# A change to a kernel

A Trainium2 kernel in raw Bass. Each change is traced through the code before it is run; then its result is given, and at the end why.

## The inputs

From the reference program:

~~~python
kernel_name = 'mk_adaln_d1_jaxref_r8_2598e1'
~~~

The reference program's inputs, by name, type and shape:

~~~text
L0_attn_x: float32 [16, 256, 256]
L0_attn_w0: float32 [2, 128, 128]
L0_attn_w1: float32 [2, 128, 128]
L0_attn_w2: float32 [2, 128, 128]
L0_attn_W_qkv: float32 [256, 768]
L0_attn_W_lr: float32 [256, 6]
L0_attn_b_lr: float32 [6]
L0_attn_W_proj: float32 [256, 256]
L0_attn_onorm_w: float32 [128]
L0_ffn_gate_w: float32 [64, 256]
L0_ffn_w_gate: float32 [64, 176, 256]
L0_ffn_w_up: float32 [64, 176, 256]
L0_ffn_w_down: float32 [64, 256, 176]
L0_ffn_sh_gate: float32 [352, 256]
L0_ffn_sh_up: float32 [352, 256]
L0_ffn_sh_down: float32 [256, 352]
L0_c: float32 [16, 256]
L0_wmod: float32 [256, 1536]
~~~

## The kernel

This version passes the check below. Parts that the changes do not touch are left out, as marked.

~~~python
from contextlib import ExitStack
import numpy as np
import concourse.bass as bass
from concourse import mybir
F32 = mybir.dt.float32
BF16 = mybir.dt.bfloat16
I32 = mybir.dt.int32
ACT = mybir.ActivationFunctionType
ALU = mybir.AluOpType
AX_X = mybir.AxisListType.X
P = 128
B, L, D = 16, 256, 256
H, HD = 2, 128
KD = D // P
N = B * L
UPB = L // P
NLR = 3 * H
CH = 64
NC = L // CH
BG = 4
NG = B // BG
E, TOPK = 64, 6
F, FS = 176, 352
# ... lines 24 to 31 stand in the diff
ZR = CT // 2
ROWS_KEPT = 10
KEEP = -(-(CAP + BG * L) // P) * P
STRETCH = KEEP + P
BUF_ROWS = E * STRETCH + P
TILES_AHEAD = 8
# ... lines 38 to 43 left out
BIG = float(1 << 17)
# ... lines 45 to 49 left out
    def take(self, name):
        self.taken.append(self.nc.alloc_semaphore(name))
        return self.taken[-1]
# ... lines 53 to 57 left out
    def __init__(self, sems, name, per, step=1, ahead=False):
        self.sem = sems.take(name)
        self.per, self.step, self.off = per, step, per if ahead else 0
# ... lines 61 to 69 left out
        for s, lag in order:
# ... lines 71 to 73 left out
    for it in range(deep):
# ... lines 75 to 77 left out
    for it in range(its, its + deep):
        body(it)
def make_identity(nc, pool, ident, done, value=1.0):
    pool.memset(ident, 0.0).then_inc(done, 1)
    pool.wait_ge(done, 1)
    pool.affine_select(out=ident, in_=ident, compare_op=ALU.not_equal, fill=value, base=0,
                       pattern=[[-1, P]], channel_multiplier=1).then_inc(done, 1)
# ... lines 85 to 88 left out
        sems = ctx.enter_context(PhaseSems(nc))
        def sb(name, shape, dt=F32):
            return ctx.enter_context(nc.sbuf_tensor("q_" + name, shape, dt))
        def ps(name, shape, dt=F32):
            return ctx.enter_context(nc.psum_tensor("q_" + name, shape, dt))
        ident = sb("ident", [P, P])
# ... lines 95 to 107 left out
        hT = sb("hT", [P, 2, KD, UPB, P])
# ... lines 109 to 113 left out
        low = sb("low", [P, TT, NLR])
# ... lines 115 to 118 left out
        psH = ps("psH", [P, 2, KD, UPB, P])
        psQ = ps("psQ", [P, UPB, 1024])
        psT = ps("psT", [P, 1024])
# ... lines 122 to 133 left out
        steps = range(-1, B + 4)
        def real(b):
            return 0 <= b < B
# ... lines 137 to 210 left out
            def turn_h(b):
                pe.wait_ge(xn_d, (b + 1) * UPB)
                if b >= 2:
                    pe.wait_ge(kept_h, (b - 1) * KD)
                for k in range(KD):
                    for u in range(UPB):
                        mm = pe.transpose(psH[:, b % 2, k, u, :], xn[:, b % 2, u, k * P:(k + 1) * P], ident[:, :])
                mm.then_inc(turned_h, 1)
# ... lines 219 to 264 left out
            def keep_h(b):
                act.wait_ge(turned_h, b + 1)
                if b >= 2:
                    act.wait_ge(made_q, (b - 1) * UPB)
                for k in range(KD):
                    act.activation(hT[:, b % 2, k, :, :].rearrange("p u t -> p (u t)"),
                                   psH[:, b % 2, k, :, :].rearrange("p u t -> p (u t)"), ACT.Identity,
                                   scale=modT[:, KD + k, b:b + 1], bias=modT[:, k, b:b + 1]).then_inc(kept_h, 1)
# ... lines 273 to 278 left out
            def silu(b, u):
                act.wait_ge(made_q, b * UPB + u + 1)
                if b >= NY:
                    act.wait_ge(kv_out[b % NY], 16 * (b // NY))
                    act.wait_ge(turned_y, (b - NY + 1) * UPB)
                act.activation(y[:, b % NY, u, :], psQ[:, u, 0:3 * D], ACT.Silu).then_inc(silu_d, 1)
# ... lines 285 to 353 left out
                def step(ins):
                    ins.then_inc(n_kept, 1)
                    done[0] += 1
                    v.wait_ge(n_kept, done[0])
# ... lines 358 to 448 left out
def phase_fast_weights(nc, T, z, key, keys, mask, run, identf, ones, low, rows, dest, first, firstT, wproj, onorm, wgate):
# ... lines 450 to 453 left out
    LOTS, Q = 3, 4
# ... lines 455 to 461 left out
    with ExitStack() as ctx:
        sems = ctx.enter_context(PhaseSems(nc))
        def sb(name, shape, dt=F32):
            return ctx.enter_context(nc.sbuf_tensor("f_" + name, shape, dt))
        def sig(name, per, step=1):
            return [Sig(sems, f"f_{name}{x}", per, step) for x in range(2)]
        identb = sb("identb", [P, P], BF16)
# ... lines 469 to 500 left out
        on = sb("on", [P, 2, D])
# ... lines 502 to 513 left out
        consts, initn, firstsq, cleared, carrier = (sems.take("f_" + n) for n in (
            "consts", "initn", "firstsq", "cleared", "carrier"))
# ... lines 516 to 518 left out
        sd, sgd, usd, u2d, ppd, dgd, dhbd, hidd = (sig(n, 1) for n in (
            "s", "sg", "us", "u2", "pp", "dg", "dhb", "hid"))
        ghalf = sig("ghalf", LOTS)
        gps, xd, sqd, xtp, xtd = (sig(n, LOTS) for n in ("gps", "x", "sq", "xtp", "xt"))
# ... lines 523 to 591 left out
            def load_x(i):
                g, c = i // (2 * NC), i // 2 % NC
                if i >= 4:
                    sp.wait_ge(x1_d, X1 * (i - 3))
                for s2 in range(2):
                    sp.dma_start(xin[CH * s2:CH * s2 + CH, i % 4, :], xv[i % 2, s2, g, c, :, :]).then_inc(x_in[i % 4], 16)
# ... lines 598 to 804 left out
            def turn_x(x, it, b):
                i = tile_of(x, it)
                pe.wait_ge(rows_d, ROWS * (i + 1))
                dst = spare_bank(b, kept_x, i + 1)
                for k in range(KD):
                    mm = pe.transpose(dst[:, k * P:(k + 1) * P], rows[:, i % RR, k * P:(k + 1) * P], identf[:, :])
                mm.then_inc(turned_x, 1)
# ... lines 812 to 1008 left out
            def update(x, it, m):
                v.wait_ge(t3p[x].sem, t3p[x].at(it, m + 1))
                v.tensor_tensor(WT[:, m, x, :, :], bank(x, m), weights(x, it)[1][m], ALU.add).then_inc(wud[x].sem, 1)
# ... lines 1012 to 1106 left out
        def _(pool):
# ... lines 1108 to 1171 left out
            def row_root(x, it, m):
                cols = slice(m * Q, (m + 1) * Q)
                pool.wait_ge(wssd[x].sem, wssd[x].at(it, m + 1))
                pool.tensor_tensor(wnr[:, x, cols], wss[:, x, cols], half[:, 0:Q], ALU.pow).then_inc(wn1[x].sem, 1)
# ... lines 1176 to 1180 left out
            for h in range(2 * (ITS + 6)):
                more = max(0, min(TOPK * (h - 6) - 1, TOPK * (TT - LATE)) - sent)
                quota[h], sent = (sent, sent + more), sent + more
            in_order(POOL_ORDER, {
# ... lines 1185 to 1202 stand in the diff
            return ctx.enter_context(nc.sbuf_tensor("t_" + name, shape, dt))
        whole = sb("whole", [P, 1], I32)
        eidx = sb("eidx", [P, E])
# ... lines 1206 to 1233 stand in the diff
        s_half = sems.take("t_half")
        block = ctx.enter_context(nc.Block(no_gpsimd_drain=True))
        marks = {}
        @block.vector
        def _(v):
            n = [0]
            def step(ins, name=None):
                ins.then_inc(s_v, 1)
                n[0] += 1
                if name:
                    marks[name] = n[0]
# ... lines 1245 to 1264 stand in the diff
            for c in range(TC):
# ... lines 1266 to 1315 stand in the diff
                v.wait_ge(s_rank, g + 1)
                step(v.tensor_scalar(valid[:, g * 2 * NC:(g + 1) * 2 * NC, :].rearrange("p (c x) e -> p x c e", x=2),
                                     psV[:, g, :].rearrange("p (x c e) -> p x c e", x=2, c=NC), float(CAP), None, ALU.is_lt))
            settle()
        @block.scalar
        def _(act):
            act.preload_act_table_set("exp_and_others")
            act.activation(z[:, :, 0:E], z[:, :, 0:E], ACT.Exp).then_inc(s_exp, 1)
            act.wait_ge(s_exp, 1)
# ... lines 1325 to 1348 stand in the diff
                for x in range(2):
                    dst = psV[:, g, x * NC * E:(x + 1) * NC * E].rearrange("p (c e) -> p c e", c=NC)
                    mine = mask[:, g * 2 * NC + x:g * 2 * NC + x + 2 * NC - 1:2, :]
                    pe.matmul(dst, early[:, :], mine, start=True, stop=False)
# ... lines 1353 to 1357 left out
        def _(pool):
            pool.iota(eidx[:, :], pattern=[[1, E]], base=0, channel_multiplier=0,
# ... lines 1360 to 1380 stand in the diff
                    pool.wait_ge(s_half, h)
                pool.memset(same[half, half], 1.0).then_inc(s_half, 1)
            pool.wait_ge(s_half, 2)
            pool.memset(cross[0:CH, CH:P], 1.0).then_inc(s_half, 1)
            pool.wait_ge(s_half, 3)
            pool.tensor_copy(early[:, :], low[:, :]).then_inc(s_half, 1)
            pool.wait_ge(s_half, 4)
            pool.memset(early[0:CH, CH:P], 0.0).then_inc(s_half, 1)
            for i in range(TT - LATE, TT):
                for k in range(TOPK):
# ... lines 1391 to 1403 stand in the diff
        def sb(name, shape, dt=F32):
            return ctx.enter_context(nc.sbuf_tensor("e_" + name, shape, dt))
        def ps(name, shape, dt=F32):
            return ctx.enter_context(nc.psum_tensor("e_" + name, shape, dt))
        xg = [sb(f"xg{i}", [P, ROW]) for i in range(GB)]
        rank = sb("rank", [P, TOPK])
        ranked = sb("ranked", [P, 2, TOPK])
        mine = sb("mine", [P, 2])
        goes = sb("goes", [P, NT], I32)
        tot = sb("tot", [P, TT])
        den = sb("den", [P, TT])
        xT = sb("xT", [P, 2, KD, P])
        sgm = sb("sgm", [P, 2, F])
        hh = sb("hh", [P, 2, F])
# ... lines 1418 to 1429 stand in the diff
        out = [sems.take(f"e_out{i}") for i in range(OB)]
        xp, xd, gup, sgd, hd, hp, htd, dp, eod = (sems.take("e_" + n) for n in (
# ... lines 1432 to 1451 stand in the diff
                sp.dma_start(xh[:, q, :, :, :].rearrange("p t a d -> p (t a d)"),
                             T["xh"][q, :, :, :, :].rearrange("p t a d -> p (t a d)")).then_inc(next_in, 16)
            PER = (E - NB) // (XR - 2)
            for q in range(XR - 2):
# ... lines 1456 to 1462 stand in the diff
            for dst, src in ((wsh[:, :, 0:FS], T["sgT"]), (wsh[:, :, FS:], T["suT"]), (wdn[:, 0:KS - 1, :], T["sdT"][0:(KS - 1) * P, :])):
                sp.dma_start(dst, src.rearrange("(k p) n -> p k n", p=P)).then_inc(next_in, 16)
            sp.dma_start(wdn[0:TAIL, KS - 1, :], T["sdT"][(KS - 1) * P:FS, :]).then_inc(next_in, 16)
            for q in range(XR - 2, XR):
                load_pair(q)
            sp.wait_ge(next_in, 16 * (4 + XR))
        @block.gpsimd
# ... lines 1470 to 1476 stand in the diff
                pool.indirect_dma_start(out=T["y"], out_offset=bass.IndirectOffsetOnAxis(goes[:, n:n + 1], 0),
                                        in_=eo[:, n % OB, :], in_offset=None,
                                        bounds_check=N * TOPK - 1, oob_is_err=False).then_inc(out[n % OB], 16)
        @block.tensor
# ... lines 1481 to 1567 stand in the diff
        def _(v):
            for s in (hd, htd):
                v.sem_inc(s, TILES_AHEAD)
            def weights(n):
                part, tiles = n // 4, slice(n % 4 * 8, n % 4 * 8 + 8)
                pt, wt = p[:, tiles, 0:E], mask[:, tiles, :]
                if part == 0:
                    v.tensor_reduce(tot[:, tiles], pt, AX_X, ALU.add).then_inc(tot_d, 1)
# ... lines 1576 to 1581 left out
                elif n == 12:
                    v.wait_ge(sum_d, 4)
                    v.scalar_tensor_tensor(out=den[:, :], in0=tot[:, :], scalar=1e-20, in1=den[:, :], op0=ALU.mult, op1=ALU.add).then_inc(den_d, 1)
# ... lines 1585 to 1587 left out
                elif part == 4:
                    v.wait_ge(den_d, 2)
                    v.tensor_tensor(pt, pt, valid[:, tiles, :], ALU.mult).then_inc(valid_d, 1)
# ... lines 1591 to 1608 stand in the diff
                    m = n - WEIGHTS
                    t, k = m // TOPK, m % TOPK
                    if m == 0:
                        v.wait_ge(weight_d, 4)
                    if m >= 2:
# ... lines 1614 to 1630 stand in the diff
    with ExitStack() as ctx:
        sems = ctx.enter_context(PhaseSems(nc))
        def sb(name, shape, dt=F32):
            return ctx.enter_context(nc.sbuf_tensor("c_" + name, shape, dt))
        def ps(name, shape, dt=F32):
            return ctx.enter_context(nc.psum_tensor("c_" + name, shape, dt))
# ... lines 1637 to 1646 left out
        psT = ps("psT", [P, 2, 512])
        psD = ps("psD", [P, 2, 512])
        made_gu, silu_d, hs_d, turned, kept, made_d, weighed, gate_d, summed = (sems.take("c_" + n) for n in (
            "gu", "silu", "hs", "turned", "kept", "made", "weighed", "gate", "summed"))
# ... lines 1651 to 1659 left out
        def real(t):
            return 0 <= t < TT
# ... lines 1662 to 1682 left out
            def gate_up(t):
                if t >= 2:
                    pe.wait_ge(hs_d, t - 1)
                for ps_, lo in ((psG, 0), (psU, FS)):
                    for k in range(KD):
                        mm = pe.matmul(ps_[:, t % 2, 0:FS], xh[:, t // 2, t % 2, 1, k * P:(k + 1) * P], wsh[:, k, lo:lo + FS], start=(k == 0), stop=(k == KD - 1))
                mm.then_inc(made_gu, 1)
# ... lines 1690 to 1697 left out
            def down(t):
                pe.wait_ge(kept, t + 1)
                if t >= 2:
                    pe.wait_ge(weighed, (t - 2) * TOPK + 1)
                for k in range(KS):
                    n = P if k < KS - 1 else TAIL
                    mm = pe.matmul(psD[:, t % 2, 0:D], hsT[0:n, t % 2, k, :], wdn[0:n, k, :], start=(k == 0), stop=(k == KS - 1))
                mm.then_inc(made_d, 1)
# ... lines 1706 to 1714 left out
            def silu(t):
                act.wait_ge(made_gu, t + 1)
                if t >= 2:
                    act.wait_ge(hs_d, t - 1)
                act.activation(sg[:, t % 2, :], psG[:, t % 2, 0:FS], ACT.Silu).then_inc(silu_d, 1)
# ... lines 1720 to 1738 left out
            def hidden(t):
                v.wait_ge(silu_d, t + 1)
                if t >= 2:
                    v.wait_ge(turned, t - 1)
                v.tensor_tensor(hs[:, t % 2, :], psU[:, t % 2, 0:FS], sg[:, t % 2, :], ALU.mult).then_inc(hs_d, 1)
# ... lines 1744 to 1774 left out
SCRATCH_KIND = "Internal"
# ... lines 1776 to 1778 left out
def program(nc, T):
    with ExitStack() as ctx:
        def kept(name, shape, dt=F32):
            return ctx.enter_context(nc.sbuf_tensor(name, shape, dt))
# ... lines 1783 to 1789 left out
        key = kept("key", [P, TT, E])
        keys = kept("keys", [P, TT, 8])
        mask = kept("mask", [P, TT, E], BF16)
        run = kept("run", [P, TT + 1, E], BF16)
        ident = kept("ident", [P, P])
        ones = kept("ones", [P, P], BF16)
        low = kept("low", [P, P], BF16)
        rows = kept("rows", [P, ROWS_KEPT, ROW])
        dest = kept("dest", [P, TT, 8], I32)
        phase_fast_weights(nc, T, z, key, keys, mask, run, ident, ones, low, rows, dest, first, firstT, wproj, onorm, wgate)
        valid = kept("valid", [P, TT, E], BF16)
# ... lines 1801 to 1815 stand in the diff
        ("wqkv", "L0_attn_W_qkv", None), ("wlr", "L0_attn_W_lr", None), ("blr", "L0_attn_b_lr", None),
        ("wproj", "L0_attn_W_proj", None), ("onorm", "L0_attn_onorm_w", None),
# ... lines 1818 to 1820 left out
def kernel(**inputs):
# ... lines 1822 to 1827 left out
    for key, name, perm in _INS:
# ... lines 1829 to 1831 left out
        tensors[key] = nc.dram_tensor(f"in_{key}", a.shape, _mybir.dt.from_np(a.dtype), kind="ExternalInput").ap()
    for key, shape in scratch_shapes().items():
        tensors[key] = nc.dram_tensor(f"scratch_{key}", shape, F32, kind=SCRATCH_KIND).ap()
    tensors["out"] = nc.dram_tensor("out_0_dram", (B, L, D), F32, kind="ExternalOutput").ap()
# ... lines 1836 to 1838 left out
~~~

## The check

Each version is built for the chip and then run in the instruction-level simulator with its race detector on. The run must end, and the outputs must be finite and agree with the reference within bounds. A version can fail by a data race, a semaphore race, a deadlock, NaN or inf, wrong values, a read of memory that it has not written, or a refusal by the build. The simulator fills memory that was never written with NaN and refuses most reads of bytes that still belong to an earlier tile. The race detector takes semaphore waits and drains, with what follows from them, as order. Queue order serves between TensorE's matmuls and transposes, except in the row-tile case below; on another engine it does not order a compute instruction's write after an earlier compute instruction's read, whatever the distance. It also counts as data races, when nothing orders them, two engines on one PSUM bank and 32-partition quadrant, reads included; two matmuls from different row tiles of one tiling mode into one bank and quadrant; and two Pool instructions in which different Q7 cores both read or both write the same 16 partitions, the cores being counted from each operand's start partition. A wait on an engine's compute instruction covers its earlier compute instructions. Most reads of SBUF or PSUM bytes last written under another tensor's name are refused, padding included.

## Change 1, to the kernel above

~~~diff
--- before.py
+++ after.py
@@ -24,8 +24,12 @@
 CAP = 2 * ((N * TOPK + E - 1) // E)
 CT = CAP // P
 TT = N // P
-NT = -(-((N * TOPK + E * (P - 1)) // P) // P) * P
+RT = P // 2
+NT = -(-((N * TOPK + E * (RT - 1)) // RT) // 16) * 8
 WRING = 8
+UP = 2 * F * KD
+WROW = UP + 2 * D
+IN_RANGE = "route clips the table's entries to these bounds"
 FIRST = 4
 LATE = 2
 ROW = D + 8
@@ -1185,18 +1189,20 @@
                 "root_o": root_o, "root_x": root_x, "send": send,"root": root, "row_root": row_root, "renorm": renorm})
             for i in range(RR // 2):
                 pool.wait_ge(rows_out[i], 16 * TOPK * len([j for j in range(TT - LATE) if j % RR // 2 == i]))
-def load_expert(sp, T, wgu, wd, ex, buf, done):
+def load_expert(sp, T, wexp, ex, buf, done):
     FH = F // 2
+    up = wexp[:, :, 0:UP].rearrange("p b (k n) -> p b k n", k=KD)
+    down = wexp[0:FH, :, UP:WROW].rearrange("p b (k n) -> p b k n", k=2)
     for c, key in enumerate(("wgT", "wuT")):
-        sp.dma_start(wgu[:, bass.ds(buf, 1), :, c * F:(c + 1) * F].rearrange("p b k n -> p (b k) n"),
+        sp.dma_start(up[:, bass.ds(buf, 1), :, c * F:(c + 1) * F].rearrange("p b k n -> p (b k) n"),
                      T[key].rearrange("e (k p) n -> e p k n", p=P)
                      [bass.ds(ex, 1), :, :, :].rearrange("e p k n -> (e p) k n")).then_inc(done, 16)
-    sp.dma_start(wd[0:FH, bass.ds(buf, 1), :, :].rearrange("p b k n -> p (b k) n"),
+    sp.dma_start(down[:, bass.ds(buf, 1), :, :].rearrange("p b k n -> p (b k) n"),
                  T["wdT"].rearrange("e (k p) n -> e p k n", p=FH)
                  [bass.ds(ex, 1), :, :, :].rearrange("e p k n -> (e p) k n")).then_inc(done, 16)
-def phase_route(nc, T, z, mask, run, ones, low, valid, slot, beyond, need, first_row, freed, wgu, wd, rows, dest):
-    TC = NT // P
-    HP = E // 2
+def phase_route(nc, T, ident, z, mask, run, ones, low, valid, slot, beyond, need, first_row, freed, wexp, rows, dest):
+    TC = -(-NT // RT)
+    NP = TC * RT
     with ExitStack() as ctx:
         sems = ctx.enter_context(PhaseSems(nc))
         def sb(name, shape, dt=F32):
@@ -1206,28 +1212,33 @@
         count = sb("count", [P, 2])
         counts = sb("counts", [P, P], BF16)
         upto = sb("upto", [P, 2 * E], BF16)
-        identb = sb("identb", [P, P], BF16)
+        pairs = sb("pairs", [P, RT], BF16)
+        perm = sb("perm", [P, P], BF16)
+        perm_s = sb("perm_s", [P, P], BF16)
+        same_s = sb("same_s", [P, P], BF16)
         early = sb("early", [P, P], BF16)
         same = sb("same", [P, P], BF16)
         cross = sb("cross", [P, P], BF16)
         tcol = sb("tcol", [P, TC])
         lane = sb("lane", [P, 2])
+        minus = sb("minus", [P, 1])
         total = sb("total", [P, E])
         end = sb("end", [P, 2 * E])
         ended = sb("ended", [P, 3, TC, E])
-        col = sb("col", [P, 4, TC])
+        col = sb("col", [P, 5, TC])
+        colb = sb("colb", [P, 5, TC], BF16)
+        step_no = sb("step_no", [P, TC])
         left = sb("left", [P, TC])
         back = sb("back", [P, TC])
-        cols = sb("cols", [P, 4 * TC, P], BF16)
-        row = sb("row", [P, 3, NT])
+        cols = sb("cols", [P, 4, TC, RT], BF16)
         outside = sb("outside", [P, 2, NT])
         upto_c = sb("upto_c", [P, 2 * NG, NC, E], BF16)
         all_c = sb("all_c", [P, 2 * NG, E], BF16)
         ahead = sb("ahead", [P, 2 * NG, E], BF16)
         psN = ctx.enter_context(nc.psum_tensor("t_psN", [P, 512], F32))
         psE = ctx.enter_context(nc.psum_tensor("t_psE", [P, 512], F32))
-        psT = ctx.enter_context(nc.psum_tensor("t_psT", [P, 2, NT], F32))
-        psL = ctx.enter_context(nc.psum_tensor("t_psL", [P, 2, NT], F32))
+        psT = ctx.enter_context(nc.psum_tensor("t_psT", [P, 512], F32))
+        psL = ctx.enter_context(nc.psum_tensor("t_psL", [P, 2, NP], F32))
         psV = ctx.enter_context(nc.psum_tensor("t_psV", [P, 4, 512], F32))
         s_pool, s_count, s_end, s_row, s_left, s_v, s_exp, s_rank, s_w, s_sent = (sems.take("t_" + n) for n in (
             "pool", "count", "end", "row", "left", "v", "exp", "rank", "w", "sent"))
@@ -1245,20 +1256,29 @@
             def settle():
                 v.wait_ge(s_v, n[0])
             step(v.memset(freed[:, 0:WRING], TILES_AHEAD))
+            step(v.tensor_tensor(pairs[:, :], ident[:, 0:RT], ident[:, RT:P], ALU.add))
+            step(v.tensor_copy(perm[:, :].rearrange("p (j h) -> p j h", h=2), ident[:, :].rearrange("p (h j) -> p j h", h=2)))
             v.wait_ge(s_count, 1)
-            step(v.tensor_scalar(whole[0:E, :], psN[0:E, 0:1], float(KEEP), float(P - 1), ALU.min, ALU.add))
+            step(v.tensor_scalar(whole[0:E, :], psN[0:E, 0:1], float(KEEP), float(RT - 1), ALU.min, ALU.add))
             step(v.tensor_scalar(total[:, :], psN[:, P:P + E], float(KEEP), None, ALU.min))
             settle()
-            step(v.tensor_scalar(whole[0:E, :], whole[0:E, :], P.bit_length() - 1, None, ALU.logical_shift_right))
+            step(v.tensor_scalar(whole[0:E, :], whole[0:E, :], RT.bit_length() - 1, None, ALU.logical_shift_right))
             settle()
-            step(v.tensor_copy(count[0:E, 0:1], whole[0:E, :]))
+            step(v.tensor_scalar(count[0:E, 0:1], whole[0:E, :], 1.0, None, ALU.max))
             settle()
             step(v.tensor_scalar(counts[0:E, :], ones[0:E, :], count[0:E, 0:1], None, ALU.mult), "counts")
+            step(v.tensor_scalar(perm_s[:, :], perm[:, :], float(STRETCH), None, ALU.mult))
             tiles = mask[:, :, :].rearrange("p (g c x) e -> p g x c e", g=NG, x=2)
             earlier = upto_c[:, :, :, :].rearrange("p (g x) c e -> p g x c e", x=2)
             for g in range(NG):
                 step(v.tensor_copy(earlier[:, g, :, 1, :], tiles[:, g, :, 0, :]))
-            v.wait_ge(s_pool, 9)
+            v.wait_ge(s_pool, 8)
+            step(v.tensor_scalar(tcol[RT:P, :], tcol[RT:P, :], float(1 - P), None, ALU.add))
+            step(v.tensor_scalar(lane[RT:P, :], lane[RT:P, :], -float(RT), None, ALU.add))
+            v.wait_ge(s_half, 2)
+            step(v.tensor_scalar(same_s[:, :], same[:, :], float(STRETCH), None, ALU.mult))
+            settle()
+            step(v.tensor_scalar(minus[:, :], lane[:, 0:1], -1.0, None, ALU.mult))
             v.wait_ge(s_end, 1)
             step(v.tensor_copy(end[:, :], psE[:, 0:2 * E]))
             settle()
@@ -1266,50 +1286,50 @@
                 step(v.scalar_tensor_tensor(out=ended[:, 0, c, :], in0=end[:, 0:E], scalar=tcol[:, c:c + 1], in1=ones[:, 0:E],
                                             op0=ALU.is_le, op1=ALU.mult, accum_out=col[:, 0, c:c + 1]))
                 step(v.scalar_tensor_tensor(out=ended[:, 1, c, :], in0=end[:, 0:E], scalar=tcol[:, c:c + 1], in1=end[:, E:2 * E],
-                                            op0=ALU.is_le, op1=ALU.mult, accum_out=col[:, 1, c:c + 1]))
+                                            op0=ALU.is_le, op1=ALU.mult, accum_out=step_no[:, c:c + 1]))
             settle()
             for c in range(TC):
                 step(v.scalar_tensor_tensor(out=ended[:, 2, c, :], in0=eidx[:, :], scalar=col[:, 0, c:c + 1], in1=total[:, :],
                                             op0=ALU.is_equal, op1=ALU.mult, accum_out=left[:, c:c + 1]))
-            step(v.tensor_tensor(col[:, 1, :], tcol[:, :], col[:, 1, :], ALU.subtract))
+            step(v.tensor_tensor(step_no[:, :], tcol[:, :], step_no[:, :], ALU.subtract))
             settle()
-            step(v.scalar_tensor_tensor(out=left[:, :], in0=col[:, 1, :], scalar=-float(P), in1=left[:, :], op0=ALU.mult, op1=ALU.add))
+            step(v.tensor_scalar(col[:, 1, :], step_no[:, :], float(RT), None, ALU.mult))
+            step(v.tensor_scalar(back[:, :], step_no[:, :], 1.0, None, ALU.min))
+            step(v.tensor_scalar(col[:, 4, :], col[:, 0, :], float(E - 1), 1.0, ALU.min, ALU.add))
             settle()
-            step(v.tensor_scalar(left[:, :], left[:, :], 0.0, float(P), ALU.max, ALU.min))
-            step(v.tensor_scalar(back[:, :], col[:, 1, :], 1.0, None, ALU.min))
+            step(v.tensor_tensor(left[:, :], left[:, :], col[:, 1, :], ALU.subtract))
             settle()
-            step(v.tensor_scalar(col[:, 2, :], left[:, :], -1.0, float(P), ALU.mult, ALU.add))
+            step(v.tensor_scalar(left[:, :], left[:, :], 0.0, float(RT), ALU.max, ALU.min))
             settle()
-            step(v.tensor_tensor(col[:, 2, :], col[:, 2, :], back[:, :], ALU.mult))
+            step(v.scalar_tensor_tensor(out=col[:, 2, :], in0=left[:, :], scalar=float(RT), in1=back[:, :], op0=ALU.subtract, op1=ALU.mult))
             settle()
-            step(v.tensor_tensor(col[:, 3, :], col[:, 2, :], left[:, :], ALU.add))
+            step(v.tensor_tensor(col[:, 3, :], left[:, :], col[:, 2, :], ALU.subtract))
+            step(v.tensor_copy(colb[:, 0:3, :], col[:, 0:3, :]))
+            step(v.tensor_copy(colb[:, 4, :], col[:, 4, :]), "colb")
             settle()
-            step(v.tensor_copy(cols[:, :, :], col[:, :, :].rearrange("p a c -> p (a c)").unsqueeze(2).broadcast_to([P, 4 * TC, P])), "cols")
-            step(v.tensor_scalar(freed[:, WRING:E], end[0:1, 0:E - WRING], float(TILES_AHEAD), None, ALU.add))
+            step(v.tensor_tensor(cols[:, :, :, :].rearrange("p a c j -> p (a c) j"),
+                                 col[:, 0:4, :].rearrange("p a c -> p (a c)").unsqueeze(2).broadcast_to([P, 4 * TC, RT]),
+                                 pairs[:, :].unsqueeze(1).broadcast_to([P, 4 * TC, RT]), ALU.mult), "cols")
+            step(v.tensor_scalar(freed[:, WRING:E], end[0:1, 0:E - WRING], float(2 * TILES_AHEAD + 1), None, ALU.add))
+            settle()
+            step(v.tensor_scalar(freed[:, WRING:E], freed[:, WRING:E], 1, None, ALU.logical_shift_right))
+            v.wait_ge(s_row, 1)
+            step(v.tensor_scalar(first_row[:, :], psV[0:1, 2, 0:2 * NT], float(E * STRETCH), None, ALU.min))
+            step(v.tensor_copy(need[:, :], psV[0:1, 3, 0:2 * NT]))
+            v.wait_ge(s_left, 1)
+            step(v.tensor_scalar(slot[:, :], psT[:, 0:NT], float(E * STRETCH), lane[:, 1:2], ALU.min, ALU.add))
             for c in range(1, NC - 1):
                 for g in range(NG):
                     step(v.tensor_tensor(earlier[:, g, :, c + 1, :], earlier[:, g, :, c, :], tiles[:, g, :, c, :], ALU.add))
                 settle()
-            v.wait_ge(s_row, 1)
-            step(v.tensor_scalar(row[:, 0, :], psT[:, 0, :], float(STRETCH), None, ALU.mult))
-            step(v.tensor_scalar(need[:, :], psT[0:1, 0, :], float(E - 1), 1.0, ALU.min, ALU.add))
-            settle()
-            step(v.scalar_tensor_tensor(out=row[:, 1, :], in0=psT[:, 1, :], scalar=float(P), in1=row[:, 0, :],
-                                        op0=ALU.mult, op1=ALU.add))
-            v.wait_ge(s_left, 1)
-            settle()
-            step(v.tensor_tensor(row[:, 2, :], row[:, 1, :], psL[:, 0, :], ALU.subtract))
-            settle()
-            step(v.tensor_scalar(first_row[:, :], row[0:1, 2, :], float(E * STRETCH), None, ALU.min))
-            step(v.tensor_scalar(slot[:, :], row[:, 2, :], float(E * STRETCH), lane[:, 1:2], ALU.min, ALU.add))
             for g in range(NG):
                 step(v.tensor_tensor(all_c[:, 2 * g:2 * g + 2, :], earlier[:, g, :, NC - 1, :], tiles[:, g, :, NC - 1, :], ALU.add))
                 step(v.tensor_copy(ahead[:, 2 * g, :], run[:, g * 2 * NC, :]))
             settle()
             for g in range(NG):
                 step(v.tensor_tensor(ahead[:, 2 * g + 1, :], run[:, g * 2 * NC, :], all_c[:, 2 * g, :], ALU.add), "ahead")
-            step(v.tensor_scalar(outside[:, 0, :], psL[:, 0, :], lane[:, 0:1], BIG, ALU.is_gt, ALU.mult))
-            step(v.tensor_scalar(outside[:, 1, :], psL[:, 1, :], lane[:, 0:1], BIG, ALU.is_le, ALU.mult))
+            step(v.tensor_scalar(outside[:, 0, :], psL[:, 0, 0:NT], minus[:, 0:1], BIG, ALU.is_lt, ALU.mult))
+            step(v.tensor_scalar(outside[:, 1, :], psL[:, 1, 0:NT], lane[:, 0:1], BIG, ALU.is_le, ALU.mult))
             settle()
             step(v.tensor_tensor(beyond[:, :], outside[:, 0, :], outside[:, 1, :], ALU.max))
             for g in range(NG):
@@ -1325,24 +1345,30 @@
         @block.sync
         def _(sp):
             for ex in range(FIRST):
-                load_expert(sp, T, wgu, wd, ex, ex, s_w)
+                load_expert(sp, T, wexp, ex, ex, s_w)
             sp.wait_ge(s_w, 48 * FIRST)
         @block.tensor
         def _(pe):
             pe.matmul(psN[0:E, 0:1], run[:, TT, :], ones[:, 0:1], start=True, stop=True)
             pe.matmul(psN[:, P:P + E], ones[:, :], run[:, TT, :], start=True, stop=True).then_inc(s_count, 1)
-            pe.wait_ge(s_pool, 9)
+            pe.wait_ge(s_pool, 5)
             pe.wait_ge(s_v, marks["counts"])
             pe.matmul(psE[:, 0:2 * E], counts[0:E, :], upto[0:E, :], start=True, stop=True).then_inc(s_end, 1)
+            pe.wait_ge(s_v, marks["colb"])
+            for c in range(TC):
+                dst = psV[0:1, 2, c * P:(c + 1) * P]
+                pe.matmul(dst, colb[:, 0, c:c + 1], perm_s[:, :], start=True, stop=False)
+                pe.matmul(dst, colb[:, 1, c:c + 1], perm[:, :], start=False, stop=False)
+                pe.matmul(dst, colb[:, 2, c:c + 1], perm[:, :], start=False, stop=True)
+                mm = pe.matmul(psV[0:1, 3, c * P:(c + 1) * P], colb[:, 4, c:c + 1], perm[:, :], start=True, stop=True)
+            mm.then_inc(s_row, 1)
             pe.wait_ge(s_v, marks["cols"])
-            for a in range(2):
-                for c in range(TC):
-                    mm = pe.matmul(psT[:, a, c * P:(c + 1) * P], cols[:, a * TC + c, :], identb[:, :], start=True, stop=True)
-            mm.then_inc(s_row, 1)
-            for a in range(2):
-                for c in range(TC):
-                    mm = pe.matmul(psL[:, a, c * P:(c + 1) * P], cols[:, (2 + a) * TC + c, :], identb[:, :], start=True, stop=True)
-            mm.then_inc(s_left, 1)
+            def table(a, n):
+                return cols[:, a:a + n, :, :].rearrange("p a c j -> p (a c j)")
+            pe.matmul(psT[:, 0:NP], same_s[:, :], table(0, 1), start=True, stop=False)
+            pe.matmul(psT[:, 0:NP], same[:, :], table(1, 1), start=False, stop=False)
+            pe.matmul(psT[:, 0:NP], same[:, :], table(2, 1), start=False, stop=True)
+            pe.matmul(psL[:, :, :].rearrange("p a n -> p (a n)"), same[:, :], table(2, 2), start=True, stop=True).then_inc(s_left, 1)
             pe.wait_ge(s_half, 5)
             pe.wait_ge(s_v, marks["ahead"])
             for g in range(NG):
@@ -1360,21 +1386,18 @@
                       allow_small_or_imprecise_dtypes=True).then_inc(s_pool, 1)
             pool.memset(upto[:, 0:E], 1.0).then_inc(s_pool, 1)
             pool.memset(upto[:, E:2 * E], 0.0).then_inc(s_pool, 1)
-            pool.memset(identb[:, :], 0.0).then_inc(s_pool, 1)
-            pool.wait_ge(s_pool, 4)
+            pool.wait_ge(s_pool, 3)
             pool.affine_select(out=upto[:, 0:E], in_=upto[:, 0:E], compare_op=ALU.is_gt, fill=0.0, base=1,
                                pattern=[[1, E]], channel_multiplier=-1).then_inc(s_pool, 1)
             pool.affine_select(out=upto[:, E:2 * E], in_=upto[:, E:2 * E], compare_op=ALU.not_equal, fill=1.0, base=0,
                                pattern=[[-1, E]], channel_multiplier=1).then_inc(s_pool, 1)
-            pool.affine_select(out=identb[:, :], in_=identb[:, :], compare_op=ALU.not_equal, fill=1.0, base=0,
-                               pattern=[[-1, P]], channel_multiplier=1).then_inc(s_pool, 1)
-            pool.iota(tcol[:, :], pattern=[[P, TC]], base=0, channel_multiplier=1,
+            pool.iota(tcol[:, :], pattern=[[P, TC]], base=0, channel_multiplier=2,
                       allow_small_or_imprecise_dtypes=True).then_inc(s_pool, 1)
             pool.iota(lane[:, :], pattern=[[1, 2]], base=0, channel_multiplier=1,
                       allow_small_or_imprecise_dtypes=True).then_inc(s_pool, 1)
             pool.memset(same[:, :], 0.0).then_inc(s_pool, 1)
             pool.memset(cross[:, :], 0.0).then_inc(s_pool, 1)
-            pool.wait_ge(s_pool, 11)
+            pool.wait_ge(s_pool, 9)
             for h in range(2):
                 half = slice(h * CH, (h + 1) * CH)
                 if h:
@@ -1391,13 +1414,12 @@
                     pool.indirect_dma_start(out=T["buf"], out_offset=bass.IndirectOffsetOnAxis(dest[:, i, k:k + 1], 0),
                                             in_=rows[:, i % ROWS_KEPT, :], in_offset=None).then_inc(s_sent, 16)
             pool.wait_ge(s_sent, 16 * TOPK * LATE)
-def phase_experts(nc, T, ident, slot, beyond, need, first_row, freed, p, mask, valid, key, keys, wk, wgu, wd, wsh, wdn, xh):
+def phase_experts(nc, T, ident, slot, beyond, need, first_row, freed, p, mask, valid, key, keys, wk, wexp, wsh, wdn, xh):
     NB = WRING
-    TI = 8
     FH = F // 2
     GB = 8
     OB = 4
-    XA = GB - 2
+    SEEN = 6
     WEIGHTS = 28
     with ExitStack() as ctx:
         sems = ctx.enter_context(PhaseSems(nc))
@@ -1418,12 +1440,15 @@
         hT = sb("hT", [P, 2, 2, P])
         eo = sb("eo", [P, OB, D])
         picked = sb("picked", [P, 2, E])
+        up2 = sb("up2", [P, 2, UP])
+        down2 = sb("down2", [FH, 2, 2 * D])
+        ring = wexp[:, :, :].rearrange("p b n -> p (b n)")
         psX = ps("psX", [P, 2, 512])
         psGU = ps("psGU", [P, 2, 512])
         psH = ps("psH", [P, 2, 512])
         psD = ps("psD", [P, 2, 512])
-        carrier, a_carrier, w_in, ready, rank_d, mine_d, goes_d = (sems.take("e_" + n) for n in (
-            "carrier", "a_carrier", "w_in", "ready", "rank", "mine", "goes"))
+        carrier, a_carrier, w_in, ready, present, up_kept, down_kept, rank_d, mine_d, goes_d = (sems.take("e_" + n) for n in (
+            "carrier", "a_carrier", "w_in", "ready", "present", "up_kept", "down_kept", "rank", "mine", "goes"))
         tot_d, chosen_d, sum_d, den_d, valid_d, weight_d = (sems.take("e_" + n) for n in (
             "tot", "chosen", "sum", "den", "valid", "weight"))
         gi = [sems.take(f"e_gi{i}") for i in range(GB)]
@@ -1432,20 +1457,21 @@
             "xp", "x", "gup", "sg", "h", "hp", "ht", "dp", "eo"))
         weighed, next_in = sems.take("e_weighed"), sems.take("e_next_in")
         block = ctx.enter_context(nc.Block(no_gpsimd_drain=True))
+        def numbers(engine, table, lo, hi, n):
+            _, values = nc.values_load_multi_w_load_instructions(
+                table[0:1, 2 * n:2 * n + 4], [engine], min_val=lo, max_val=hi, skip_runtime_bounds_check_because=IN_RANGE)
+            return {n + i // 2: values[i // 2 * 2:i // 2 * 2 + 2] for i in (0, 2)}
         def thru(n):
             return TILES_AHEAD + 1 + n
-        def steps(eng, step, after):
-            for n in range(NT + after):
-                step(n, n % TI)
         def real(n, lag):
-            return not isinstance(n, int) or 0 <= n - lag < NT
+            return 0 <= n - lag < NT
         @block.sync
         def _(sp):
             sp.sem_inc(ready, FIRST)
             for m in range(2):
-                sp.wait_ge(gi[m], 16)
+                sp.wait_ge(gi[m], 32)
             for ex in range(FIRST, NB):
-                load_expert(sp, T, wgu, wd, ex, ex, w_in)
+                load_expert(sp, T, wexp, ex, ex, w_in)
                 sp.wait_ge(w_in, (ex - FIRST + 1) * 48)
                 sp.sem_inc(ready, 1)
             def load_pair(q):
@@ -1456,7 +1482,7 @@
                 with sp.Fori(NB + q * PER, NB + (q + 1) * PER) as ex:
                     sp.wait_ge(dp, sp.value_load(freed[0:1, bass.ds(ex, 1)], min_val=1, max_val=TILES_AHEAD + NT))
                     sp.sem_inc(carrier, 1)
-                    load_expert(sp, T, wgu, wd, ex, ex % NB, w_in)
+                    load_expert(sp, T, wexp, ex, ex % NB, w_in)
                     sp.wait_ge(w_in, (ex - (FIRST - 1)) * 48)
                     sp.sem_inc(ready, 1)
                 load_pair(q)
@@ -1470,7 +1496,14 @@
         def _(pool):
             pool.iota(rank[:, :], pattern=[[1, TOPK]], base=1, channel_multiplier=0,
                       allow_small_or_imprecise_dtypes=True).then_inc(rank_d, 1)
+            def has_come(m):
+                pool.wait_ge(ready, pool.value_load(need[0:1, 2 * m + 1:2 * m + 2], min_val=1, max_val=E))
+                pool.sem_inc(present, 1)
+            for m in range(SEEN):
+                has_come(m)
             for n in range(NT):
+                if n + SEEN < NT:
+                    has_come(n + SEEN)
                 pool.wait_ge(goes_d, n + 1)
                 pool.wait_ge(eod, thru(n))
                 pool.sem_inc(carrier, 1)
@@ -1481,87 +1514,120 @@
         def _(pe):
             for s in (xp, gup, hp, dp):
                 pe.sem_inc(s, TILES_AHEAD)
-            def turn_x(n, j):
-                pe.wait_ge(gi[j % GB], (n - j) // TI * 16 + 16 if isinstance(n, int) else (n - j + TI) * (16 // TI))
+            at = {}
+            def find(n):
+                for m, (e1, _) in numbers(mybir.EngineType.PE, need, 1, E, n).items():
+                    at[m] = pe.snap((e1 + (NB - 1)) % NB * WROW)
+            def turn_x(n):
+                pe.wait_ge(gi[n % GB], n // GB * 32 + 32)
                 pe.wait_ge(xd, thru(n - 2))
                 for k in range(KD):
-                    mm = pe.transpose(psX[:, j % 2, k * P:(k + 1) * P], xg[j % GB][:, k * P:(k + 1) * P], ident[:, :])
+                    mm = pe.transpose(psX[:, n % 2, k * P:(k + 1) * P], xg[n % GB][:, k * P:(k + 1) * P], ident[:, :])
                 mm.then_inc(xp, 1)
-            def expert_of(n):
-                e1 = pe.value_load(need[0:1, n:n + 1] if isinstance(n, int) else need[0:1, bass.ds(n, 1)],
-                                   min_val=1, max_val=E)
-                return e1, pe.snap((e1 + (NB - 1)) % NB)
-            def gate_up(n, j, expert):
-                e1, buf = expert
-                pe.wait_ge(ready, e1)
+            def gate_up(n):
+                pe.wait_ge(up_kept, n + 1)
                 pe.wait_ge(xd, thru(n))
                 pe.wait_ge(hd, thru(n - 2))
                 for k in range(KD):
-                    mm = pe.matmul(psGU[:, j % 2, 0:2 * F], xT[:, j % 2, k, :],
-                                   wgu[:, bass.ds(buf, 1), k, :].rearrange("p b n -> p (b n)"),
+                    pe.matmul(psGU[0:RT, n % 2, 0:2 * F], xT[:, n % 2, k, 0:RT], ring[:, bass.ds(at[n] + k * 2 * F, 2 * F)],
+                              start=(k == 0), stop=(k == KD - 1))
+                    mm = pe.matmul(psGU[RT:P, n % 2, 0:2 * F], xT[:, n % 2, k, RT:P], up2[:, n % 2, k * 2 * F:(k + 1) * 2 * F],
                                    start=(k == 0), stop=(k == KD - 1))
                 mm.then_inc(gup, 1)
-            def turn_h(n, j):
+            def turn_h(n):
                 pe.wait_ge(hd, thru(n))
                 pe.wait_ge(htd, thru(n - 2))
-                pe.transpose(psH[0:FH, j % 2, 0:P], hh[:, j % 2, 0:FH], ident[:, :])
-                pe.transpose(psH[0:FH, j % 2, P:2 * P], hh[:, j % 2, FH:F], ident[:, :]).then_inc(hp, 1)
-            def down(n, j, expert):
+                pe.transpose(psH[0:FH, n % 2, 0:P], hh[:, n % 2, 0:FH], ident[:, :])
+                pe.transpose(psH[0:FH, n % 2, P:2 * P], hh[:, n % 2, FH:F], ident[:, :]).then_inc(hp, 1)
+            def down(n):
                 pe.wait_ge(htd, thru(n))
                 pe.wait_ge(eod, thru(n - 2))
-                buf = bass.ds(expert[1], 1)
+                pe.wait_ge(down_kept, n + 1)
                 for k in range(2):
-                    mm = pe.matmul(psD[:, j % 2, 0:D], hT[0:FH, j % 2, k, :],
-                                   wd[0:FH, buf, k, :].rearrange("p b n -> p (b n)"), start=(k == 0), stop=(k == 1))
+                    pe.matmul(psD[0:RT, n % 2, 0:D], hT[0:FH, n % 2, k, 0:RT], ring[0:FH, bass.ds(at[n] + UP + k * D, D)],
+                              start=(k == 0), stop=(k == 1))
+                    mm = pe.matmul(psD[RT:P, n % 2, 0:D], hT[0:FH, n % 2, k, RT:P], down2[:, n % 2, k * D:(k + 1) * D],
+                                   start=(k == 0), stop=(k == 1))
                 mm.then_inc(dp, 1)
-            def step(n, j):
-                if real(n, 1):
-                    up = expert_of(n - 1)
-                    gate_up(n - 1, (j - 1) % TI, up)
-                if real(n, 3):
-                    out_of = expert_of(n - 3)
-                if real(n, 0):
-                    turn_x(n, j)
-                if real(n, 2):
-                    turn_h(n - 2, (j - 2) % TI)
-                if real(n, 3):
-                    down(n - 3, (j - 3) % TI, out_of)
-            steps(pe, step, 3)
+                del at[n]
+            def each(stage, n):
+                for m in (n, n + 1):
+                    if 0 <= m < NT:
+                        stage(m)
+            for n in range(-2, NT + 2, 2):
+                each(gate_up, n)
+                each(down, n - 2)
+                each(turn_x, n + 2)
+                if 0 <= n + 2 < NT:
+                    find(n + 2)
+                each(turn_h, n)
         @block.scalar
         def _(act):
             for s in (xd, eod, sgd):
                 act.sem_inc(s, TILES_AHEAD)
+            def silu(n):
+                act.wait_ge(gup, thru(n))
+                act.activation(sgm[:, n % 2, :], psGU[:, n % 2, 0:F], ACT.Silu).then_inc(sgd, 1)
+            def keep_x(n):
+                act.wait_ge(xp, thru(n))
+                act.wait_ge(gup, thru(n - 2))
+                act.activation(xT[:, n % 2, :, :].rearrange("p k t -> p (k t)"), psX[:, n % 2, 0:KD * P],
+                               ACT.Copy).then_inc(xd, 1)
+            def keep_out(n):
+                act.wait_ge(dp, thru(n))
+                if n >= OB:
+                    act.wait_ge(out[n % OB], n // OB * 16)
+                act.activation(eo[:, n % OB, :], psD[:, n % 2, 0:D], ACT.Copy).then_inc(eod, 1)
+            rows, experts = {}, {}
+            def find_rows(n):
+                rows.update(numbers(mybir.EngineType.Activation, first_row, 0, E * STRETCH, n))
+            def find_experts(n):
+                experts.update(numbers(mybir.EngineType.Activation, need, 1, E, n))
             def load_x(m):
                 if m >= GB:
                     act.wait_ge(xp, thru(m - GB))
                     act.wait_ge(goes_d, m - GB + 1)
-                at = act.value_load(first_row[0:1, m:m + 1], min_val=0, max_val=E * STRETCH)
                 act.sem_inc(a_carrier, 1)
-                act.dma_start(xg[m % GB][:, :], T["buf"][bass.ds(at, P), :]).then_inc(gi[m % GB], 16)
-            def step(n, j):
-                if real(n, 1):
-                    b = (j - 1) % 2
-                    act.wait_ge(gup, thru(n - 1))
-                    act.activation(sgm[:, b, :], psGU[:, b, 0:F], ACT.Silu).then_inc(sgd, 1)
+                for h, at in enumerate(rows.pop(m)):
+                    act.dma_start(xg[m % GB][h * RT:(h + 1) * RT, :], T["buf"][bass.ds(at, RT), :]).then_inc(gi[m % GB], 16)
+            def keep_up(n):
+                e1 = experts.pop(n)[1]
+                act.wait_ge(present, n + 1)
+                act.wait_ge(gup, thru(n - 2))
+                act.sem_inc(a_carrier, 1)
+                act.activation(up2[:, n % 2, :], ring[:, bass.ds((e1 + (NB - 1)) % NB * WROW, UP)], ACT.Copy).then_inc(up_kept, 1)
+            for n in (0, 2):
+                find_rows(n)
+                load_x(n)
+                load_x(n + 1)
+            act.preload_act_table_set("silu_and_others")
+            find_experts(0)
+            keep_up(0)
+            keep_up(1)
+            for n in range(-2, NT + 2, 2):
+                if real(n, -6):
+                    find_rows(n + 6)
+                if 2 <= n + 2 < NT:
+                    find_experts(n + 2)
                 if real(n, 0):
-                    act.wait_ge(xp, thru(n))
-                    act.wait_ge(gup, thru(n - 2))
-                    act.activation(xT[:, j % 2, :, :].rearrange("p k t -> p (k t)"), psX[:, j % 2, 0:KD * P],
-                                   ACT.Copy).then_inc(xd, 1)
-                if real(n, 3):
-                    m, b = n - 3, (j - 3) % TI
-                    act.wait_ge(dp, thru(m))
-                    if m >= OB:
-                        act.wait_ge(out[b % OB], m // OB * 16)
-                    act.activation(eo[:, b % OB, :], psD[:, b % 2, 0:D], ACT.Copy).then_inc(eod, 1)
-                for m in range(loaded(n - 1), min(loaded(n), NT)):
-                    load_x(m)
-            def loaded(n):
-                return min(2 * n + 4, n + XA + 1)
-            for m in range(loaded(-1)):
-                load_x(m)
-            act.preload_act_table_set("silu_and_others")
-            steps(act, step, 3)
+                    silu(n)
+                    if real(n, -2):
+                        keep_up(n + 2)
+                if real(n, -6):
+                    load_x(n + 6)
+                if real(n, 0):
+                    silu(n + 1)
+                    if real(n, -2):
+                        keep_up(n + 3)
+                if real(n, 2):
+                    keep_out(n - 2)
+                if real(n, -6):
+                    load_x(n + 7)
+                if real(n, -2):
+                    keep_x(n + 2)
+                    keep_x(n + 3)
+                if real(n, 2):
+                    keep_out(n - 1)
             for b in range(OB):
                 act.wait_ge(out[b], 16 * (NT // OB))
         @block.vector
@@ -1591,18 +1657,17 @@
                 elif part == 5:
                     v.wait_ge(valid_d, n - 19)
                     v.tensor_tensor(pt, pt, den[:, tiles].unsqueeze(2).broadcast_to([P, 8, E]), ALU.mult).then_inc(weight_d, 1)
-            def step(n, j):
-                if real(n, 1):
-                    m, b = n - 1, (j - 1) % 2
-                    v.wait_ge(hp, thru(m))
-                    v.wait_ge(dp, thru(m - 2))
-                    v.tensor_copy(hT[0:FH, b, :, :].rearrange("p k t -> p (k t)"), psH[0:FH, b, 0:2 * P]).then_inc(htd, 1)
-                if real(n, 0):
-                    v.wait_ge(gi[n % GB], n // GB * 16 + 16)
-                    if n >= 2:
-                        v.wait_ge(goes_d, n - 1)
-                    v.scalar_tensor_tensor(out=ranked[:, n % 2, :], in0=xg[n % GB][:, D:D + TOPK], scalar=slot[:, n:n + 1], in1=rank[:, :],
-                                           op0=ALU.is_equal, op1=ALU.mult, accum_out=mine[:, n % 2:n % 2 + 1]).then_inc(mine_d, 1)
+            def keep_h(n):
+                v.wait_ge(hp, thru(n))
+                v.wait_ge(dp, thru(n - 2))
+                v.tensor_copy(hT[0:FH, n % 2, :, :].rearrange("p k t -> p (k t)"), psH[0:FH, n % 2, 0:2 * P]).then_inc(htd, 1)
+            def own(n):
+                v.wait_ge(gi[n % GB], n // GB * 32 + 32)
+                if n >= 2:
+                    v.wait_ge(goes_d, n - 1)
+                v.scalar_tensor_tensor(out=ranked[:, n % 2, :], in0=xg[n % GB][:, D:D + TOPK], scalar=slot[:, n:n + 1], in1=rank[:, :],
+                                       op0=ALU.is_equal, op1=ALU.mult, accum_out=mine[:, n % 2:n % 2 + 1]).then_inc(mine_d, 1)
+            def weigh(n):
                 if n < WEIGHTS:
                     weights(n)
                 if WEIGHTS <= n < WEIGHTS + TT * TOPK:
@@ -1614,17 +1679,35 @@
                         v.wait_ge(weighed, m - 1)
                     v.scalar_tensor_tensor(out=picked[:, m % 2, :], in0=key[:, t, :], scalar=keys[:, t, k:k + 1], in1=p[:, t, 0:E],
                                            op0=ALU.is_equal, op1=ALU.mult, accum_out=wk[:, k, t:t + 1]).then_inc(weighed, 1)
+            def hidden(n):
+                v.wait_ge(sgd, thru(n))
+                v.wait_ge(hp, thru(n - 2))
+                v.tensor_tensor(hh[:, n % 2, :], psGU[:, n % 2, F:2 * F], sgm[:, n % 2, :], ALU.mult).then_inc(hd, 1)
+            def leave(n):
+                v.wait_ge(mine_d, n + 1)
+                v.tensor_scalar(goes[:, n:n + 1], xg[n % GB][:, ROW - 1:ROW], mine[:, n % 2:n % 2 + 1], beyond[:, n:n + 1],
+                                ALU.add, ALU.max).then_inc(goes_d, 1)
+            experts = {}
+            def keep_down(n):
+                v.wait_ge(up_kept, n + 1)
+                v.wait_ge(dp, thru(n - 2))
+                at = (experts.pop(n)[1] + (NB - 1)) % NB * WROW + UP
+                v.tensor_copy(down2[:, n % 2, :], ring[0:FH, bass.ds(at, 2 * D)]).then_inc(down_kept, 1)
+            v.wait_ge(rank_d, 1)
+            for n in range(0, NT + 2, 2):
+                if real(n, 2):
+                    keep_h(n - 2)
+                    keep_h(n - 1)
                 if real(n, 0):
-                    b = j % 2
-                    v.wait_ge(sgd, thru(n))
-                    v.wait_ge(hp, thru(n - 2))
-                    v.tensor_tensor(hh[:, b, :], psGU[:, b, F:2 * F], sgm[:, b, :], ALU.mult).then_inc(hd, 1)
-                if real(n, 0):
-                    v.wait_ge(mine_d, n + 1)
-                    v.tensor_scalar(goes[:, n:n + 1], xg[n % GB][:, ROW - 1:ROW], mine[:, n % 2:n % 2 + 1], beyond[:, n:n + 1],
-                                    ALU.add, ALU.max).then_inc(goes_d, 1)
-            v.wait_ge(rank_d, 1)
-            steps(v, step, 1)
+                    for m in (n, n + 1):
+                        own(m)
+                        weigh(m)
+                    for m in (n, n + 1):
+                        hidden(m)
+                        leave(m)
+                    experts.update(numbers(mybir.EngineType.DVE, need, 1, E, n))
+                    keep_down(n)
+                    keep_down(n + 1)
             v.wait_ge(weighed, TT * TOPK)
 def phase_combine(nc, T, ident, wk, wsh, wdn, xh):
     GR = 5
@@ -1801,15 +1884,15 @@
         wk = kept("wk", [P, TOPK, TT])
         slot = kept("slot", [P, NT])
         beyond = kept("beyond", [P, NT])
-        need = kept("need", [1, NT], I32)
-        first_row = kept("first_row", [1, NT], I32)
+        need = kept("need", [1, 2 * NT], I32)
+        first_row = kept("first_row", [1, 2 * NT], I32)
         freed = kept("freed", [1, E], I32)
         wsh = kept("wsh", [P, KD, 2 * FS])
         wdn = kept("wdn", [P, KS, D])
         xh = kept("xh", [P, XR, 2, 2, D])
-        with nc.sbuf_tensor("wgu", [P, WRING, KD, 2 * F], F32) as wgu, nc.sbuf_tensor("wd", [P, WRING, 2, D], F32) as wd:
-            phase_route(nc, T, z, mask, run, ones, low, valid, slot, beyond, need, first_row, freed, wgu, wd, rows, dest)
-            phase_experts(nc, T, ident, slot, beyond, need, first_row, freed, z, mask, valid, key, keys, wk, wgu, wd, wsh, wdn, xh)
+        with nc.sbuf_tensor("wexp", [P, WRING, WROW], F32) as wexp:
+            phase_route(nc, T, ident, z, mask, run, ones, low, valid, slot, beyond, need, first_row, freed, wexp, rows, dest)
+            phase_experts(nc, T, ident, slot, beyond, need, first_row, freed, z, mask, valid, key, keys, wk, wexp, wsh, wdn, xh)
         phase_combine(nc, T, ident, wk, wsh, wdn, xh)
 _INS = [("x", "L0_attn_x", None), ("w0", "L0_attn_w0", None), ("w1", "L0_attn_w1", None), ("w2", "L0_attn_w2", None),
         ("w0T", "L0_attn_w0", (0, 2, 1)), ("w1T", "L0_attn_w1", (0, 2, 1)), ("w2T", "L0_attn_w2", (0, 2, 1)),
~~~

### Trace

1. Hunks in order.
 - Constants: RT=64, a new NT, UP=704, WROW=1216.
 - `load_expert`: one buffer `wexp` replaces `wgu` and `wd`.
 - Route tensors: `pairs`, `perm`, `perm_s`, `same_s`, `minus`, `colb`, `step_no` added; psT is [P,512], psL is [P,2,NP].
 - Route Vector: half-tile arithmetic, with `first_row` and `need` taken from psV banks 2 and 3.
 - Route PE: new matmuls, marks "colb" and "cols".
 - Route Pool: `identb` gone, s_pool counts shifted.
 - Experts: `up2`, `down2`, `ring`; semaphores `present`, `up_kept`, `down_kept`; gi steps of 32; PE, Act and Vector loops in pairs.
 - Program: `need` and `first_row` are 2*NT wide.

2. Sizes. CAP=768, KEEP=1792, STRETCH=1920. (24576+64*63)//64=447; ceil(447/16)*8=224=NT, so there are 448 half tiles. TC=4, NP=256. `max(...,1.0)` gives an empty expert one half tile, and the bound of 63 spare rows each is exceeded only by one row per empty expert. The weight work needs 28+32*6=220 steps, within 224. NT//OB=56 and NT//GB=28 are whole.

3. PSUM in route: psN 1, psE 1, psT 1, psL 2*256*4=2048 bytes=1, psV 4, total 8 banks. The psL matmul streams 512 columns into one bank. `psV[0:1, 2, c*P:...]` reaches 512 columns.

4. Does the index map hold? `tcol`=128c+2p; for p>=64, adding 1-128 gives 128c+2(p-64)+1. `perm[p, 2j+h]=ident[p, 64h+j]`, so column c*128+2j+h of psV takes lane 64h+j: half tile 2n+h with n=64c+j. `pairs` has a one where p mod 64 is j, and `same` sums only the half holding m, so psT[m,n] takes the same half. Both tables agree.

5. Arithmetic. With left=L and back=1, col2=L-64 and the row is 1920e+64s+(L-64). `outside[0]` tests L-64 < -lane, which is lane < 64-L, the repeated rows. col3 is 64, or L at step 0; psL<=lane marks the tail. Past the end col0=64 and the row is at least E*STRETCH, clipped. bf16 holds 1920=15*128, multiples of 64 up to 256*64, and -64..64 exactly. `colb[:, 3]` is unwritten, and PE reads only 0, 1, 2 and 4.

6. Pool counts: eidx 1, memsets 3, selects 5, tcol 6, lane 7, same 8, cross 9. PE's wait for 5 covers `upto`. Vector's wait for 8 covers tcol, lane and the zeroing of `same`; `v.wait_ge(s_half, 2)` covers its ones. PE reads `same` after "cols", a step Vector issues after that wait. `minus` follows a settle after lane's update, and tcol is read after the settle behind `end`.

7. Vector hazards. step_no, left, col2 and col3 each sit behind a settle. `freed` is written, settled, then shifted. The colb copies read settled columns. Value: (end+17)>>1 = 9+(end-1)//2 = thru of the last pair touching the expert. For end=6: 11=thru(2), correct. At most (448+17)>>1=232=TILES_AHEAD+NT.

8. Could the rank matmuls overwrite psV banks 2 and 3 while Vector reads them? They wait `marks["ahead"]`, set after the first_row and need steps. Before that PE writes psT and psL, other banks. Each start=True group in psV bank 2 finishes its three matmuls before the next clears the bits. Closed.

9. load_expert: b has stride 1216 and size 1, so `(b k)` merges as `(e p)` does on the source, where strides also do not chain. wexp is 8*1216*4=38912 bytes, equal to 22528+16384. up2 and down2 add 9728 bytes. The total cannot be formed from the printed lines.

10. PE tiling. gate_up writes psGU[0:64] and psGU[64:128], K=128, interleaving two groups in one bank. The Trainium skill's page on PSUM says bits are cleared per bank and written quadrants, so quadrants 0-1 and 2-3 are independent. Both use the same rows, hence no different row tiles. Down uses K=88 from partition 0 in both halves. 352 and 256 columns fit a bank.

11. Buffers in experts.
 - `up2[n%2]`: keep_up(n) waits gup thru(n-2), the reader. `down2`: keep_down(n) waits dp thru(n-2).
 - `sgm`: silu(n) follows gup(n), whose PE waited hd thru(n-2).
 - `hh`, `hT`, `xT`: waits on hp, dp and gup of n-2 stand.
 - `xg`: load_x(m) waits xp(m-8) and goes_d m-7; goes_d follows mine_d, so `own` has read.
 - gi: two DMAs of 16 per load, waits n//8*32+32; SP waits 32. The next load on that slot follows xp, which follows the full 32.
 - `ring`: SP overwrites after dp of the last pair; down(n) waited down_kept, and gate_up waited up_kept, so all three readers are before it.
 - Is a first-half expert present for PE? `need` does not fall with index and Pool waits for entry 2m+1; Act waits present, PE waits up_kept.

12. First trips. Act loads 0-3, then keep_up(0), keep_up(1). At n=-2 it loads 4 and 5, then keep_x(0), keep_x(1). PE at -2 does turn_x(0), turn_x(1), find(0). At n=0 gate_up needs up_kept 1 and 2 and xd, all available; silu(0), keep_up(2), silu(1) follow; Vector's hidden(0), hidden(1) feed turn_h. Middle, n=100: Act's keep_out(98) needs down(98), which PE issues before turn_x(102); keep_x(102) comes after it on Act. down(98) needs eod of 96, from Act's trip 98. Last: n=224 runs down(222), down(223) and keep_out for both; Vector's trip 224 runs keep_h for both. All dictionary entries exist when used and `del at[n]` comes in down.

13. Can Pool block itself? At step n it waits for tile n+6 before scattering n. If half tile 2n+13 belongs to expert e, the seven experts between hold at least one half each, so expert e-8 ends by half 2n+5, tile n+2. dp(n+2), n even, needs gate_up(n+5), hence `present` n+6, given by has_come(n+5) in Pool's step n-1. It also needs eod(n), hence scatter n-4, already issued. keep_down(n+2) needs up_kept n+3 and dp(n). No cycle; the floor of one half tile per expert and SEEN=6 close it. With n odd the pair reaches only gate_up(n+4).

14. Buffer rows: a first tile reads 64 rows from an expert's base, fewer than the 128 of the passing version; later ones shift back into filled rows. The past-end tile reads 64 rows at E*STRETCH, inside BUF_ROWS. The clearing lines are left out.

15. Builder names such as `values_load_multi_w_load_instructions` rest on unseen code, as does register pressure: PE keeps about six snapped offsets. Nothing printed shows a refusal.

16. Weighing: no fault was found. The riskiest new access is the ring read by three engines against SP's reload, closed by `freed` together with the down_kept and up_kept waits before dp. Space and register allocation remain the residual risk. The forecast is a pass.

Verdict before the run: it passes the check (chance of passing: 82 in 100).

### Result

The version passed the check. It also gave the right result on a Trainium2 chip.

## Why change 1 passed

A near version was refused by the build:

~~~text
loaded_wait: it waits on a semaphore against a value that is loaded from memory and that nothing bounds; a chip waits for ever on a negative one: load it with value_load(min_val=, max_val=), which asserts them, or wait against max(value, 0): ['Activation_tmp_load_need_33279', 'Activation_tmp_load_need_33281', 'Activation_tmp_load_need_33362', 'Activation_tmp_load_need_33364', 'Activation_tmp_load_need_33440', 'Activation_tmp_load_need_334
~~~

From that version to this one:

~~~diff
--- before.py
+++ after.py
@@ -1420,5 +1420,5 @@
     GB = 8
     OB = 4
-    XA = GB - 2
+    SEEN = 6
     WEIGHTS = 28
     with ExitStack() as ctx:
@@ -1448,6 +1448,6 @@
         psH = ps("psH", [P, 2, 512])
         psD = ps("psD", [P, 2, 512])
-        carrier, a_carrier, w_in, ready, up_kept, down_kept, rank_d, mine_d, goes_d = (sems.take("e_" + n) for n in (
-            "carrier", "a_carrier", "w_in", "ready", "up_kept", "down_kept", "rank", "mine", "goes"))
+        carrier, a_carrier, w_in, ready, present, up_kept, down_kept, rank_d, mine_d, goes_d = (sems.take("e_" + n) for n in (
+            "carrier", "a_carrier", "w_in", "ready", "present", "up_kept", "down_kept", "rank", "mine", "goes"))
         tot_d, chosen_d, sum_d, den_d, valid_d, weight_d = (sems.take("e_" + n) for n in (
             "tot", "chosen", "sum", "den", "valid", "weight"))
@@ -1497,5 +1497,12 @@
             pool.iota(rank[:, :], pattern=[[1, TOPK]], base=1, channel_multiplier=0,
                       allow_small_or_imprecise_dtypes=True).then_inc(rank_d, 1)
+            def has_come(m):
+                pool.wait_ge(ready, pool.value_load(need[0:1, 2 * m + 1:2 * m + 2], min_val=1, max_val=E))
+                pool.sem_inc(present, 1)
+            for m in range(SEEN):
+                has_come(m)
             for n in range(NT):
+                if n + SEEN < NT:
+                    has_come(n + SEEN)
                 pool.wait_ge(goes_d, n + 1)
                 pool.wait_ge(eod, thru(n))
@@ -1586,5 +1593,5 @@
             def keep_up(n):
                 e1 = experts.pop(n)[1]
-                act.wait_ge(ready, e1)
+                act.wait_ge(present, n + 1)
                 act.wait_ge(gup, thru(n - 2))
                 act.sem_inc(a_carrier, 1)
~~~

The easiest place to break was the wait that tells ScalarE an expert's weights have arrived. In the near version, `keep_up` had `act.wait_ge(ready, e1)`. Its `e1` comes from `numbers`, which loads `need` with `skip_runtime_bounds_check_because=IN_RANGE`, so no assert bounds it. The message states the rule: a semaphore wait against a loaded value that nothing bounds is refused, because a chip waits for ever on a negative one. It names `Activation_tmp_load_need_33279` and others, which are ScalarE loads of `need`.

In this version `keep_up` has `act.wait_ge(present, n + 1)`, a constant. The loaded wait moves to Pool in `has_come`, as `pool.value_load(need[0:1, 2 * m + 1:2 * m + 2], min_val=1, max_val=E)`, the bounded form that the message asks for. On ScalarE and VectorE the loaded expert number now serves only as an address, and so does the one on PE.

The detour adds a risk of deadlock, since Pool also issues the scatters. At step n it waits for tile n+6. At least one half tile per expert and eight ring buffers put the release needed at tile n+2 or earlier. For even n that needs `present` n+6, which step n-1 has already given. `SEEN = 6` therefore holds.

The trace in hindsight. The forecast was right. Step 13 decided the liveness of the new `present` route, and its counts hold on recount: half 2n+13, seven experts between, half 2n+5, tile n+2. Step 11 names "Act waits present", but no step asks whether a wait may use a loaded value without bounds, which is what the near version was refused for.

Step 15 is false in "PE keeps about six snapped offsets": `at` holds four at most, since `down` deletes n-2 and n-1 before `find(n + 2)` adds two. It also rests on left-out builder code. Steps 9 and 14 stop at a total and clearing lines that are not printed. The result settles the doubts about space, registers and clearing for this version.

To carry over. When a change makes an engine wait for a semaphore value read from a table, check that the load asserts its bounds. If the wait moves to another engine, check that this engine's other duties cannot be needed before the wait ends.
